# A change to a kernel

A Trainium2 kernel in raw Bass. Each change is traced through the code before it is run; then its result is given, and at the end why.

## The inputs

The reference program's inputs, by name, type and shape:

~~~text
L0_attn_x: float32 [4, 256, 256]
L0_attn_Wq: float32 [256, 256]
L0_attn_bq: float32 [256]
L0_attn_Wk: float32 [256, 256]
L0_attn_bk: float32 [256]
L0_attn_Wv: float32 [256, 256]
L0_attn_bv: float32 [256]
L0_attn_Wo: float32 [256, 256]
L0_attn_bo: float32 [256]
L0_ffn_router_weight: float32 [64, 256]
L0_ffn_gate_up_proj: float32 [64, 256, 192]
L0_ffn_down_proj: float32 [64, 96, 256]
L0_c: float32 [4, 256]
L0_wmod: float32 [256, 1536]
~~~

## The kernel

This version passes the check below. Parts that the changes do not touch are left out, as marked.

~~~python
import concourse.bass as bass
from concourse import mybir
from contextlib import ExitStack
def adaln_moe_program(nc, x, wqkvT, bias, woT, routerT, gate_up, down, cond, wmod,
                      rope, consts, token_ids, out):
    FP32, BF16, FP16 = mybir.dt.float32, mybir.dt.bfloat16, mybir.dt.float16
    I32, U32 = mybir.dt.int32, mybir.dt.uint32
    ACT, ALU, AX = mybir.ActivationFunctionType, mybir.AluOpType, mybir.AxisListType
    B, S, H = x.shape
    P = 128
    TPB = S // P
    HC = H // P
    NH = 16
    D = H // NH
    E, _, GU = gate_up.shape
    I = GU // 2
    K = 8
    CAP = 128
    TOK = B * S
    SLOTS = E * CAP
    ROW = H + 4
    NACC = 4
    ACCROWS = TOK + CAP
    EW = HC * (GU + 1) + H
    EARLY = 32
    GRP = 8
    SCALE = 1.0 / float(D) ** 0.5
    EPS = 1e-5
    FAR = -3.0e38
    BIGSLOT = 2 * SLOTS
    slot_rows = nc.dram_tensor("slot_rows", [SLOTS, ROW], FP32, kind="Internal").ap()
    sums = [nc.dram_tensor(f"sum{a}", [ACCROWS, H], FP32, kind="Internal").ap() for a in range(NACC)]
    LAST = GRP
    mod_dram = nc.dram_tensor("mod_rows", [B, 6 * H], FP32, kind="Internal").ap()
    ctx = ExitStack()
    with ctx:
        def sb(name, shape, dt=FP32):
            return ctx.enter_context(nc.sbuf_tensor(name, shape, dt))
        def sem(name):
            return ctx.enter_context(nc.semaphore(name))
        arena = sb("arena", [P, E * EW])
        x_sb = sb("x_sb", [P, B * TPB, H])
        gbB = sb("gbB", [P, B, H])
        rows = sb("rows", [P, TPB, ROW])
        cst = sb("cst", [P, 4 * P + NH + E])
        ident = cst[:, 0:P]
        tok = sb("tok", [P, B * TPB + 1], I32)
        router_sb = sb("router_sb", [P, HC, E])
        zero_row = sb("zero_row", [P, ROW])
        expert_w = arena[:, :].rearrange("p (e w) -> p e w", w=EW)
        NXE = 8
        stage = sb("stage", [P, NXE * (ROW + 1) + 2 * HC * CAP + 6 * I + 2 * CAP + NACC * H])
        def region(whole, at, limit):
            cur = [at]
            def take(shape, dt=FP32, parts=P):
                n = 1
                for d in shape:
                    n *= d
                w = n * (2 if dt in (BF16, FP16) else 4) // 4
                v = whole[0:parts, cur[0]:cur[0] + w]
                cur[0] += w
                assert cur[0] <= limit
                v = v if dt == FP32 else v.bitcast(dt)
                names = "abcde"[:len(shape)]
                if len(shape) == 1:
                    return v
                return v.rearrange("p (" + " ".join(names) + ") -> p " + " ".join(names), **dict(zip(names, shape)))
            return take
        ffn = region(stage, 0, stage.shape[1])
        xe = ffn([NXE, ROW])
        xeT = ffn([2, HC * CAP])
        tanhg = ffn([2, I])
        hid0 = ffn([2, I])
        hid = ffn([2, I])
        hidT = ffn([2, CAP], parts=I)
        gatew = ffn([NXE])
        ye = ffn([NACC, H])
        SC = TPB * S - P
        scratch = region(arena, EARLY * EW, E * EW)
        probT = scratch([2, 4 * SC])
        v_aug = scratch([TPB, NH, 32])
        qT = scratch([NH // 2, S], FP16)
        kT = scratch([NH // 2, S], FP16)
# ... lines 84 to 96 left out
        mod_sb = scratch([6 * H], parts=B)
        before = region(arena, EARLY * EW, EARLY * EW + 2 * 4 * SC)
        wmod_sb = before([HC, 6 * H])
        at = EARLY * EW + 2 * 4 * SC + TPB * NH * 32
        before = region(arena, at, at + NH * S)
        bias_p = before([3, P], BF16, parts=4 * H // P)
        at += NH * S // 2 + HC * S + TPB * H + (TPB + 1) * 2 * H + TPB * NH * 4 * D
        before = region(arena, at, at + 8 * H)
        bias_f = before([2, P], parts=4 * H // P)
        at += 2 * 512
        before = region(arena, at, at + 4 * H)
        mod_t = before([2, 2, H], parts=B)
        early = region(stage, 0, stage.shape[1])
        rope_sb = sb("rope_sb", [P, TPB, 2, D])
        ident16 = early([P], FP16)
        identb = early([P], BF16)
        maskb = early([P], BF16)
        maskTb = early([P], BF16)
        prefixb = early([P], BF16)
        onesb = early([P], BF16)
        pickb = early([NH, P], BF16)
        ones3 = early([P], BF16, parts=3)
        bias3 = early([4 * H], BF16, parts=3)
        condT = sb("condT", [P, 4, HC, B])
        modT = sb("modT", [P, 4, B])
        stats = sb("stats", [P, B * TPB, 6])
        mv1 = sb("mv1", [P, B * TPB, 2])
        rs1 = sb("rs1", [P, 4, B * TPB])
        mv2 = sb("mv2", [P, TPB, 2])
        rs2 = sb("rs2", [P, 4, TPB])
        rmax = sb("rmax", [P, TPB, NH])
        negr = early([TPB, NH])
        neg2 = early([TPB, 2, 4, NH], BF16)
        negT = early([S], BF16)
        rden = sb("rden", [P, TPB, NH])
        logit = early([TPB, E])
        logit_rep = early([TPB, E])
        top8 = sb("top8", [P, TPB, K])
        exp8 = sb("exp8", [P, TPB, K])
        sum8 = sb("sum8", [P, TPB])
        sel = early([TPB, E], BF16)
        seen = early([TPB + 1, E], BF16)
        code = early([2, TPB, E])
        code8 = sb("code8", [P, TPB, K])
        slot_idx = sb("slot_idx", [P, TPB, K], U32)
        bank = [ctx.enter_context(nc.psum_tensor(f"bank{i}", [P, 512], FP32)) for i in range(8)]
        bank16 = [b[:, :].bitcast(FP16) for b in bank]
# ... lines 144 to 149 left out
        s_w = sem("attn_weights_loaded")
        s_bias = sem("bias_loaded")
        s_b3 = sem("bias3_moved")
        s_md = sem("mod_stored")
        s_mb = sem("mod_broadcast")
        s_ew = sem("early_experts_loaded")
        s_lw = [sem(f"late_experts_loaded{n}") for n in range(2)]
        s_fill = sem("slots_filled")
        s_zero = sem("zero_row_ready")
        vch = sem("vector_chain")
        ach = sem("scalar_chain")
        gch = sem("gpsimd_chain")
        g_csts = sem("consts_converted")
# ... lines 163 to 204 left out
        a_h2T = sem("h2T_ready")
        p_log = sem("logits_in_bank")
        v_top = sem("top8_ready")
        a_sum = sem("sum8_ready")
        v_sel = sem("picks_ready")
        p_cum = sem("ranks_in_bank")
        v_rank = sem("ranks_bank_free")
        v_slot = sem("slots_ready")
        g_free = sem("rows_free")
        g_scat = sem("rows_scattered")
        g_rcol = sem("router_columns")
        xe_ld = [sem(f"slot_rows_loaded{j}") for j in range(NXE)]
        p_xeT = sem("xeT_in_bank")
        a_xeT = sem("xeT_ready")
        p_gu = sem("gate_up_in_bank")
        a_tg = sem("tanh_gate_ready")
        a_w = sem("gate_weight_ready")
        v_hid = sem("hidden_ready")
        p_hidT = sem("hiddenT_in_bank")
        a_hidT = sem("hiddenT_ready")
        p_ye = sem("expert_out_in_bank")
        v_ye = sem("expert_out_ready")
        added = [sem(f"added{a}") for a in range(NACC)]
        sum_ld = [[sem(f"sums_loaded{n}_{b}") for b in range(B)] for n in range(2)]
        v_out = sem("out_ready")
        s_out = sem("out_stored")
        groups = [[par + 8 * half + 2 * i for i in range(4)] for par in range(2) for half in range(2)]
        row0 = [64 * (g // 2) for g in range(4)]
        part = arena[:, 0:NACC * B * TPB * H].rearrange("p (n b a t h) -> p n b a t h", n=2, b=B, a=2, t=TPB)
        def sum_of(e):
            return e % NACC if e < E - LAST else e % 2
        def adds_before(e, a):
            return sum(1 for n in range(e) if sum_of(n) == a)
        ALL = range(TPB)
        def back_bank(what, alt):
            return bank[{"attT": (6, 3), "o": (7, 1), "h2T": (0, 2), "router": (7, 1)}[what][alt]]
        def tiles(ts):
            return slice(ts[0], ts[-1] + 1)
        def rope_part(t, n):
            return (rope1[:, t, n * H:(n + 1) * H].rearrange("p (h o d) -> p h o d", h=NH, o=1)
                    .broadcast_to([P, NH, 2, D]))
        block = ctx.enter_context(nc.Block())
        def linker(eng, chain):
            n = [0]
            def link(ins):
                n[0] += 1
                ins.then_inc(chain, 1)
                eng.wait_ge(chain, n[0])
            def clear():
                eng.sem_clear(chain)
                n[0] = 0
            return link, clear
        @block.sync
        def _(sp):
            wm = wmod.rearrange("(k p) n -> p k n", p=P)
            xr = x.rearrange("b (t p) h -> p (b t) h", p=P)
            sp.dma_start(condT[:, 0, :, :], cond).then_inc(s_ct, 16)
            sp.dma_start(bias_f[:, 0, :], bias).then_inc(s_bias, 16)
            sp.dma_start(x_sb[:, 0:TPB, :], xr[:, 0:TPB, :]).then_inc(s_x0, 16)
            sp.dma_start(wmod_sb[:, :, 0:2 * H], wm[:, :, 0:2 * H]).then_inc(s_m0, 16)
# ... lines 265 to 270 left out
            sp.dma_start(wo_sb, woT.rearrange("(k p) n -> p k n", p=P)).then_inc(s_w2, 16)
            sp.dma_start(router_sb[:, :, :], routerT.rearrange("(k p) n -> p k n", p=P)).then_inc(s_w2, 16)
            sp.wait_ge(g_bias, 1)
            for third in range(3):
                sp.dma_start(bias3[third:third + 1, :].rearrange("c (k n) -> c k n", n=P),
                             bias_p[:, third, :]).then_inc(s_b3, 16)
            def load_experts(e0, s):
                e1 = e0 + GRP
                for k in range(HC):
                    sp.dma_start(expert_w[:, e0:e1, k * (GU + 1):k * (GU + 1) + GU],
                                 gate_up[e0:e1, k * P:(k + 1) * P, :].rearrange("e p f -> p e f")).then_inc(s, 16)
                sp.dma_start(expert_w[0:I, e0:e1, HC * (GU + 1):EW],
                             down[e0:e1, :, :].rearrange("e i h -> i e h")).then_inc(s, 16)
            sp.wait_ge(s_zero, 1)
            def fill_slots(n):
                sp.dma_start(slot_rows[n * 1024:(n + 1) * 1024, :].rearrange("(e c) r -> c e r", c=CAP),
                             zero_row[:, None, :].broadcast_to([P, 8, ROW])).then_inc(s_fill, 16)
            for n in range(2):
                fill_slots(n)
            sp.wait_ge(v_mod, 1)
            sp.dma_start(mod_dram[:, 2 * H:], mod_sb[:, 2 * H:]).then_inc(s_md, 16)
            sp.wait_ge(s_md, 16)
            sp.dma_start(modB, mod_dram[None, :, 2 * H:5 * H].broadcast_to([P, B, 3 * H])).then_inc(s_mb, 16)
            sp.dma_start(gbB[:, :, :], mod_dram[None, :, 5 * H:6 * H].broadcast_to([P, B, H])).then_inc(s_mb, 16)
            for n in range(2, 8):
                fill_slots(n)
            for a in range(NACC):
                sp.dma_start(sums[a].rearrange("(n p) h -> p n h", p=P),
                             zero_row[:, None, 0:H].broadcast_to([P, ACCROWS // P, H])).then_inc(s_fill, 16)
            for e0 in range(0, EARLY, GRP):
                load_experts(e0, s_ew)
            def load_four(e):
                for k in range(HC):
                    sp.dma_start(expert_w[:, bass.ds(e, 4), k * (GU + 1):k * (GU + 1) + GU],
                                 gate_up[bass.ds(e, 4), k * P:(k + 1) * P, :].rearrange("e p f -> p e f")).then_inc(s_lw[1], 16)
                sp.dma_start(expert_w[0:I, bass.ds(e, 4), HC * (GU + 1):EW],
                             down[bass.ds(e, 4), :, :].rearrange("e i h -> i e h")).then_inc(s_lw[1], 16)
            sp.wait_ge(v_slot, B * TPB)
            late = list(range(EARLY, E, GRP))
            for e0 in late[:2]:
                load_experts(e0, s_lw[0])
            sp.wait_ge(g_scat, 16 * K * B * TPB)
            def load_slots(i, j, first):
                e = GRP * i + j
                if not first:
                    sp.wait_ge(added[j % NACC], 16 * (2 * i - 1 + j // NACC))
                sp.dma_start(xe[:, j, :], slot_rows.rearrange("(e c) r -> c e r", c=CAP)[:, e, :]).then_inc(xe_ld[j], 16)
            for j in range(GRP):
                load_slots(0, j, True)
            with sp.Fori(1, 3) as i:
                for j in range(GRP):
                    load_slots(i, j, False)
                    if j % 4 == 0:
                        load_four(i * GRP + j + E - EARLY // 2 - GRP)
            with sp.Fori(3, E // GRP) as i:
                for j in range(GRP):
                    load_slots(i, j, False)
            for pair in (1, 0):
                for a in (2 * pair, 2 * pair + 1):
                    sp.wait_ge(added[a], 16 * adds_before(E, a))
                for b in range(B):
                    for a in range(2):
                        sp.dma_start(part[:, pair, b, a, :, :],
                                     sums[2 * pair + a][b * S:(b + 1) * S, :].rearrange("(t p) h -> p t h", p=P)
                                     ).then_inc(sum_ld[pair][b], 16)
            for b in range(B):
                sp.wait_ge(v_out, b + 1)
                sp.dma_start(out[b].rearrange("(t p) h -> p t h", p=P), x_sb[:, bass.ts(b, TPB), :]).then_inc(s_out, 16)
            sp.wait_ge(s_out, 16 * B)
        @block.gpsimd
        def _(pool):
            link, clear = linker(pool, gch)
            nc.gpsimd.memset(ones3, 1.0)
            pool.wait_ge(s_bias, 16)
            link(nc.gpsimd.tensor_copy(bias_p[:, 0, :], bias_f[:, 0, :]))
            link(nc.gpsimd.tensor_tensor(bias_f[:, 1, :], bias_f[:, 0, :], bias_p[:, 0, :], ALU.subtract))
            link(nc.gpsimd.tensor_copy(bias_p[:, 1, :], bias_f[:, 1, :]))
            link(nc.gpsimd.tensor_tensor(bias_f[:, 0, :], bias_f[:, 1, :], bias_p[:, 1, :], ALU.subtract))
            nc.gpsimd.tensor_copy(bias_p[:, 2, :], bias_f[:, 0, :]).then_inc(g_bias, 1)
            link(nc.gpsimd.memset(zero_row[:, :], 0.0))
            pool.wait_ge(s_c, 48)
            nc.gpsimd.tensor_copy(zero_row[:, H + 2:H + 3].bitcast(I32), tok[:, B * TPB:B * TPB + 1]).then_inc(s_zero, 1)
            nc.gpsimd.memset(rows[:, :, H + 3:H + 4], 0.0).then_inc(g_free, 1)
            nc.gpsimd.tensor_copy(ident16, ident)
            nc.gpsimd.memset(v_aug, 0.0).then_inc(g_zv, 1)
            pool.wait_ge(g_zv, 1)
            nc.gpsimd.memset(v_aug[:, :, :, D:D + 1], 1.0)
            nc.gpsimd.tensor_copy(identb, ident)
            nc.gpsimd.tensor_copy(maskb, cst[:, P:2 * P]).then_inc(g_csts, 1)
            nc.gpsimd.tensor_copy(maskTb, cst[:, 2 * P:3 * P])
            nc.gpsimd.tensor_copy(prefixb, cst[:, 3 * P:4 * P])
            nc.gpsimd.memset(onesb, 1.0)
            nc.gpsimd.tensor_copy(pickb[:, :, :], cst[:, 4 * P:4 * P + NH, None].broadcast_to([P, NH, P])).then_inc(g_csts, 1)
            pool.wait_ge(s_w2, 32)
            def router_columns(e0, e1):
                for k in range(HC):
                    c = k * (GU + 1) + GU
                    nc.gpsimd.tensor_copy(expert_w[:, e0:e1, c:c + 1],
                                          router_sb[:, k, e0:e1].rearrange("p (e o) -> p e o", o=1)).then_inc(g_rcol, 1)
            router_columns(0, EARLY)
            pool.wait_ge(s_fill, 16 * (8 + NACC))
            def scatter(b):
                for t in range(TPB):
                    pool.wait_ge(v_slot, TPB * b + t + 1)
                    for k in range(K):
                        pool.indirect_dma_start(
                            slot_rows, bass.IndirectOffsetOnAxis(ap=slot_idx[:, t, k:k + 1], axis=0),
                            rows[:, t, :], None, bounds_check=SLOTS - 1, oob_is_err=False).then_inc(g_scat, 16)
            for b in range(B):
                scatter(b)
                pool.wait_ge(g_scat, 16 * K * (b + 1) * TPB)
                if b < B - 1:
                    nc.gpsimd.memset(rows[:, :, H + 3:H + 4], 0.0).then_inc(g_free, 1)
            router_columns(EARLY, E)
            def add_expert(e):
                a, j = sum_of(e), e % GRP
                pool.wait_ge(v_ye, e + 1)
                if adds_before(e, a):
                    pool.wait_ge(added[a], 16 * adds_before(e, a))
                pool.indirect_dma_start(
                    sums[a], bass.IndirectOffsetOnAxis(ap=xe[:, j, H + 2:H + 3].bitcast(U32), axis=0),
                    ye[:, j % NACC, :], None, bounds_check=ACCROWS - 1, oob_is_err=True,
                    compute_op=ALU.add).then_inc(added[a], 16)
            for e in range(E):
                add_expert(e)
        @block.scalar
        def _(act):
            link, clear = linker(act, ach)
            act.wait_ge(s_ct, 16)
            nc.scalar.activation(condT[:, 1, :, :], condT[:, 0, :, :], ACT.Tanh, scale=0.5).then_inc(a_tanh, 1)
            nc.scalar.preload_act_table_set("natural_log_exp_and_others")
            def rstd_guess(rs):
                link(nc.scalar.activation(rs[:, 1, :], rs[:, 0, :], ACT.Ln))
                return nc.scalar.activation(rs[:, 2, :], rs[:, 1, :], ACT.Exp, scale=-0.5)
            act.wait_ge(v_var1, 1)
            rstd_guess(rs1[:, :, 0:TPB]).then_inc(a_rs1, 1)
            act.wait_ge(v_modT, 1)
            def front(it):
                act.wait_ge(p_xnT, it + 1)
                for k in range(HC):
                    nc.scalar.activation(h1T[:, k, :], bank[3][:, k * S:(k + 1) * S], ACT.Identity,
                                         bias=modT[:, k, bass.ts(it, 1)], scale=modT[:, 2 + k, bass.ts(it, 1)]).then_inc(a_h1T, 1)
            def high(it, t):
                act.wait_ge(v_rope, TPB * it + t + 1)
                nc.scalar.activation(q_split[:, t, :, 0:2, :], rope_part(t, 0), ACT.Copy).then_inc(a_hi, 1)
                nc.scalar.activation(k_split[:, t, :, 0::2, :], rope_part(t, 1), ACT.Copy).then_inc(a_hi, 1)
            def softmax(b, it):
                n = 0
                for g in range(4):
                    if g >= 2:
                        act.wait_ge(p_pv, 4 * b + g - 1)
                    for part in range(3):
                        act.wait_ge(p_s2, 12 * b + n + 1)
                        dst = probT[:, g % 2, part * 512:(part + 1) * 512]
                        nc.scalar.activation(dst, bank[4 + n % 3][:, :], ACT.Exp, scale=SCALE).then_inc(a_exp, 1)
# ... lines 426 to 428 left out
                    if g >= 2:
                        half = g - 2
                        act.wait_ge(p_pv, 4 * b + 2 * half + 2)
                        nc.scalar.activation(att_sb[:, half, :], bank[7][:, :], ACT.Copy).then_inc(a_att, 1)
            def v_copy(it):
                act.wait_ge(p_qkv, TPB * (it + 1))
                nc.scalar.activation(v_aug[:, :, :, 0:D], bank[3][:, :].rearrange("p (t h d) -> p t h d", t=TPB, h=NH),
                                     ACT.Copy).then_inc(a_vaug, 1)
            def k_copy(it, t):
                act.wait_ge(p_qkT, 4 * it + 2 * t + 2)
                src = bank16[(0, 3)[t]].rearrange("p (g q) -> p g q", q=P)
                nc.scalar.activation(kT[:, :, t * P:(t + 1) * P], src, ACT.Copy).then_inc(a_kT, 1)
            def att_copy(ts, n, alt):
                act.wait_ge(p_attT, n)
                q = slice(ts[0] * P, (ts[-1] + 1) * P)
                nc.scalar.activation(attT[:, :, q], back_bank("attT", alt)[:, :].rearrange("p (k q) -> p k q", k=HC)[:, :, q],
                                     ACT.Copy).then_inc(a_attT, 1)
            def rstd(ts, n):
                act.wait_ge(v_x2, n)
                rstd_guess(rs2[:, :, tiles(ts)]).then_inc(a_rs2, 1)
            def h2_copy(ts, n, alt):
                act.wait_ge(p_h2T, n)
                q = slice(ts[0] * P, (ts[-1] + 1) * P)
                nc.scalar.activation(h2T[:, :, q], back_bank("h2T", alt)[:, :].rearrange("p (k q) -> p k q", k=HC)[:, :, q],
                                     ACT.Copy).then_inc(a_h2T, 1)
            def exp_sums(ts, n):
                act.wait_ge(v_top, n)
                for t in ts:
                    nc.scalar.activation(exp8[:, t, :], top8[:, t, :], ACT.Exp, bias=rows[:, t, H:H + 1],
                                         accum_out=sum8[:, t:t + 1]).then_inc(a_sum, 1)
            def negs(it):
                act.wait_ge(p_negT, it + 1)
                nc.scalar.activation(negT, bankb[0][:, 0:S], ACT.Copy).then_inc(a_negT, 1)
            front(0)
            act.wait_ge(v_var1, 2)
            rstd_guess(rs1[:, :, TPB:]).then_inc(a_rs1, 1)
            act.wait_ge(p_mod, 1)
            for n in range(1, 3):
                nc.scalar.activation(mod_sb[:, n * 512:(n + 1) * 512], bank[4 + n][0:B, :], ACT.Copy).then_inc(a_mod, 1)
            high(0, 0)
            high(0, 1)
            act.wait_ge(g_csts, 1)
            v_copy(0)
            k_copy(0, 0)
# ... lines 473 to 502 left out
            def expert_steps(i, j, first, last):
                s = GRP * i + j
                if not last:
                    act.wait_ge(p_xeT, s + 1)
                    if not (first and j < 2):
                        act.wait_ge(p_gu, s - 1)
                    nc.scalar.activation(xeT[:, j % 2, :], bank[j % 2][:, 0:HC * CAP], ACT.Copy).then_inc(a_xeT, 1)
                if not (first and j < 1) and not (last and j > 0):
                    q = (j - 1) % GRP
                    act.wait_ge(p_gu, s)
                    if not (first and j < 3):
                        act.wait_ge(v_hid, s - 2)
                    nc.scalar.activation(tanhg[:, q % 2, :], bank[2 + q % 2][:, 0:I], ACT.Tanh, scale=0.5).then_inc(a_tg, 1)
                    if not (first and j < GRP + 1):
                        act.wait_ge(v_ye, s - GRP)
                    nc.scalar.activation(gatew[:, q:q + 1], bank[2 + q % 2][:, GU:GU + 1], ACT.Exp,
                                         bias=xe[:, q, H:H + 1]).then_inc(a_w, 1)
                if not (first and j < 2) and not (last and j > 1):
                    q = (j - 2) % GRP
                    act.wait_ge(p_hidT, s - 1)
                    if not (first and j < 4):
                        act.wait_ge(p_ye, s - 3)
                    nc.scalar.activation(hidT[:, q % 2, :], bank[4 + q % 2][0:I, 0:CAP], ACT.Copy).then_inc(a_hidT, 1)
            for j in range(GRP):
                expert_steps(0, j, True, False)
            with act.Fori(1, E // GRP) as i:
                for j in range(GRP):
                    expert_steps(i, j, False, False)
            for j in range(3):
                expert_steps(E // GRP, j, False, True)
        @block.tensor
        def _(pe):
            mm = nc.tensor.matmul
            pe.wait_ge(v_silu, 1)
            pe.wait_ge(s_m0, 16)
            for n in range(4):
                for k in range(HC):
                    last = mm(bank[4][:, n * B:(n + 1) * B], wmod_sb[:, k, n * P:(n + 1) * P], condT[:, 3, k, :],
                              start=k == 0, stop=k == HC - 1)
            last.then_inc(p_modT, 1)
            pe.wait_ge(s_c, 48)
            def mod_rows():
                pe.wait_ge(s_m, 16)
                for n in range(1, 3):
                    for k in range(HC):
                        last = mm(bank[4 + n][0:B, :], condT[:, 3, k, :], wmod_sb[:, k, n * 512:(n + 1) * 512],
                                  start=k == 0, stop=k == HC - 1)
                last.then_inc(p_mod, 1)
            def front(it):
                pe.wait_ge(v_xn, it + 1)
                for t in range(TPB):
                    for k in range(HC):
                        last = nc.tensor.transpose(bank[3][:, k * S + t * P:k * S + (t + 1) * P],
                                                   xn[:, t, k * P:(k + 1) * P], ident)
                last.then_inc(p_xnT, 1)
            def qkv(it, t, what=(0, 1)):
                pe.wait_ge(a_h1T, HC * (it + 1))
                for n in what:
                    dst, c0, c1 = ((bank[1 + t][:, :], 0, 2 * H), (bank[3][:, t * H:(t + 1) * H], 2 * H, 3 * H))[n]
                    for k in range(HC):
                        mm(dst, h1T[:, k, t * P:(t + 1) * P], wqkv_sb[:, k, c0:c1], start=k == 0, stop=False)
                    last = mm(dst, ones3, bias3[:, c0:c1], start=False, stop=True)
                if 1 in what:
                    last.then_inc(p_qkv, 1)
# ... lines 567 to 575 left out
            def scores_for_max(it, n0, n1, b):
                if n0 == 0:
                    pe.wait_ge(v_qT, TPB * (it + 1))
                    pe.wait_ge(a_kT, TPB * (it + 1))
                for n in range(n0, n1):
                    g, part = n // 3, n % 3
                    r = slice(row0[g], row0[g] + 64)
                    heads, qt = ((groups[g], 0), (groups[g][0:2], 1), (groups[g][2:4], 1))[part]
                    bk = bank[4 + n % 3]
                    if n >= 3:
                        pe.wait_ge(v_max, 12 * it + n - 2)
                    elif b is None and n == 1:
                        pe.wait_ge(v_mod, 1)
                    w = (qt + 1) * P
                    view = bk[:, 0:len(heads) * w].rearrange("p (h k) -> p h k", k=w)
                    mm(view[:, :, w - P:w], identb, maskb[:, None, :].broadcast_to([P, len(heads), P]),
                       start=True, stop=False, skip_group_check=True)
                    for i, h in enumerate(heads):
                        last = mm(view[:, i, :], qT[r, h // 2, qt * P:(qt + 1) * P], kT[r, h // 2, 0:w],
                                  start=False, stop=i == len(heads) - 1, skip_group_check=True)
                    last.then_inc(p_s1, 1)
            def neg_transposes(it):
                pe.wait_ge(v_neg, it + 1)
                for t in range(TPB):
                    last = nc.tensor.transpose(bankb[0][:, t * P:(t + 1) * P],
                                               neg2[:, t, :, :, :].rearrange("p a c h -> p (a c h)"), identb)
                last.then_inc(p_negT, 1)
# ... lines 603 to 640 left out
            def att_transposes(b):
                pe.wait_ge(a_att, 2 * b + 2)
                for t in range(TPB):
                    for g in range(4):
                        last = nc.tensor.transpose(bank[4 + t][:, g * P:(g + 1) * P],
                                                   att_sb[:, g // 2, (g % 2) * S + t * P:(g % 2) * S + (t + 1) * P], ident)
                    last.then_inc(p_attq, 1)
# ... lines 648 to 661 left out
            def h2_transposes(ts, n, alt):
                pe.wait_ge(v_h2, n)
                for t in ts:
                    for k in range(HC):
                        last = nc.tensor.transpose(back_bank("h2T", alt)[:, k * S + t * P:k * S + (t + 1) * P],
                                                   rows[:, t, k * P:(k + 1) * P], ident)
                last.then_inc(p_h2T, 1)
            def router(ts, n, alt):
                pe.wait_ge(a_h2T, n)
                for t in ts:
                    for k in range(HC):
                        last = mm(back_bank("router", alt)[:, t * E:(t + 1) * E], h2T[:, k, t * P:(t + 1) * P],
                                  router_sb[:, k, :], start=k == 0, stop=k == HC - 1)
                last.then_inc(p_log, 1)
            def ranks(ts, n, alt):
                pe.wait_ge(v_sel, n)
                for t in ts:
                    dst = back_bank("router", alt)[:, 256 + t * E:256 + (t + 1) * E]
                    mm(dst, prefixb, sel[:, t, :], start=True, stop=False)
                    last = mm(dst, onesb, seen[:, t, :], start=False, stop=True)
                last.then_inc(p_cum, 1)
            def one_round(it, more):
# ... lines 684 to 686 left out
                att_transposes(b)
                split_transposes(it, 1)
                o_proj(b, ALL, it, 0)
                scores_for_max(it, 0, 3, b)
                if more:
                    front(it + 1)
                    qkv(it + 1, 0)
                scores_for_max(it, 3, 6, b)
                h2_transposes(ALL, it, 0)
                scores_for_max(it, 6, 9, b)
                router(ALL, it, 0)
                scores_for_max(it, 9, 10, b)
                if more:
                    qkv(it + 1, 1, (0,))
                scores_for_max(it, 10, 12, b)
                if more:
                    qkv(it + 1, 1, (1,))
                neg_transposes(it)
                ranks(ALL, it, 0)
            front(0)
            pe.wait_ge(s_w, 16)
            pe.wait_ge(s_b3, 48)
            qkv(0, 0)
            mod_rows()
            qkv(0, 1)
            pe.wait_ge(s_w2, 32)
            pe.wait_ge(g_csts, 1)
# ... lines 714 to 722 left out
            neg_transposes(0)
            with pe.Fori(1, B - 1) as it:
                one_round(it, True)
            one_round(B - 1, False)
            attend(B - 1)
            att_transposes(B - 1)
            for t in ALL:
                o_proj(B - 1, (t,), B + t, t)
            for t in ALL:
                h2_transposes((t,), B + t, t)
                router((t,), B + t, t)
            for t in ALL:
                ranks((t,), B + t, t)
            pe.wait_ge(v_slot, TPB * B)
            pe.wait_ge(g_rcol, HC)
            pe.wait_ge(s_ew, 16 * 3 * EARLY // GRP)
            def expert_steps(i, j, first, last_):
                s = GRP * i + j
                if not last_:
                    pe.wait_ge(xe_ld[j], 16 * i + 16)
                    if not (first and j < 2):
                        pe.wait_ge(a_xeT, s - 1)
                    for k in range(HC):
                        last = nc.tensor.transpose(bank[j % 2][:, k * CAP:(k + 1) * CAP], xe[:, j, k * P:(k + 1) * P], ident)
                    last.then_inc(p_xeT, 1)
                if not (first and j < 1) and not (last_ and j > 0):
                    q = (j - 1) % GRP
                    pe.wait_ge(a_xeT, s)
                    if not (first and j < 3):
                        pe.wait_ge(v_hid, s - 2)
                        pe.wait_ge(a_w, s - 2)
                    for k in range(HC):
                        last = mm(bank[2 + q % 2][:, 0:GU + 1], xeT[:, q % 2, k * CAP:(k + 1) * CAP],
                                  expert_w[:, s - 1, k * (GU + 1):(k + 1) * (GU + 1)], start=k == 0, stop=k == HC - 1)
                    last.then_inc(p_gu, 1)
                if not (first and j < 2) and not (last_ and j > 1):
                    q = (j - 2) % GRP
                    pe.wait_ge(v_hid, s - 1)
                    if not (first and j < 4):
                        pe.wait_ge(a_hidT, s - 3)
                    nc.tensor.transpose(bank[4 + q % 2][0:I, 0:CAP], hid[:, q % 2, :], ident).then_inc(p_hidT, 1)
                if not (first and j < 3):
                    q = (j - 3) % GRP
                    pe.wait_ge(a_hidT, s - 2)
                    if not (first and j < 5):
                        pe.wait_ge(v_ye, s - 4)
                    mm(bank[6 + q % 2][:, 0:H], hidT[:, q % 2, :], expert_w[0:I, s - 3, HC * (GU + 1):EW],
                       start=True, stop=True).then_inc(p_ye, 1)
            for j in range(GRP):
                expert_steps(0, j, True, False)
            with pe.Fori(1, EARLY // GRP) as i:
                for j in range(GRP):
                    expert_steps(i, j, False, False)
            pe.wait_ge(g_rcol, 2 * HC)
            half = (E - EARLY) // GRP // 2
            for n in range(2):
                pe.wait_ge(s_lw[n], 16 * 3 * half * (1, 2)[n])
                with pe.Fori(EARLY // GRP + n * half, EARLY // GRP + (n + 1) * half) as i:
                    for j in range(GRP):
                        expert_steps(i, j, False, False)
            for j in range(3):
                expert_steps(E // GRP, j, False, True)
        @block.vector
        def _(dve):
            link, clear = linker(dve, vch)
            V = nc.vector
            dve.wait_ge(a_tanh, 1)
            link(V.scalar_tensor_tensor(condT[:, 2, :, :], condT[:, 1, :, :], 1.0, condT[:, 0, :, :], ALU.add, ALU.mult))
            V.tensor_scalar(condT[:, 3, :, :], condT[:, 2, :, :], 0.5, None, ALU.mult).then_inc(v_silu, 1)
            def statistics(n0, n1):
                for n in range(n0, n1):
                    link(V.bn_stats(stats[:, n, :], x_sb[:, n, :]))
                for n in range(n0, n1):
                    link(V.bn_aggr(mv1[:, n, :], stats[:, n, :]))
                V.tensor_scalar(rs1[:, 0, n0:n1], mv1[:, n0:n1, 1], EPS, None, ALU.add).then_inc(v_var1, 1)
            def refine(rs):
                link(V.tensor_tensor(rs[:, 1, :], rs[:, 2, :], rs[:, 2, :], ALU.mult))
                link(V.tensor_tensor(rs[:, 1, :], rs[:, 1, :], rs[:, 0, :], ALU.mult))
                link(V.tensor_scalar(rs[:, 1, :], rs[:, 1, :], -0.5, 1.5, ALU.mult, ALU.add))
                link(V.tensor_tensor(rs[:, 3, :], rs[:, 1, :], rs[:, 2, :], ALU.mult))
# ... lines 803 to 810 left out
            def modulation_rows():
                dve.wait_ge(a_mod, 2)
                link(V.tensor_scalar(mod_sb[:, 4 * H:5 * H], mod_sb[:, 4 * H:5 * H], 1.0, None, ALU.add))
                g = mod_sb[:, 2 * H:].rearrange("p (n h) -> p n h", h=H)[:, 0::3, :]
                link(V.tensor_scalar(mod_t[:, 0, :, :], g, 0.0, 2.0, ALU.is_ge, ALU.mult))
                link(V.tensor_scalar(mod_t[:, 0, :, :], mod_t[:, 0, :, :], 1.0, None, ALU.subtract))
                link(V.scalar_tensor_tensor(mod_t[:, 1, :, :], g, -1.0, g, ALU.mult, ALU.max))
                V.scalar_tensor_tensor(g, mod_t[:, 1, :, :], 0.25, mod_t[:, 0, :, :], ALU.max, ALU.mult).then_inc(v_mod, 1)
# ... lines 819 to 842 left out
            def low(it, t):
                dve.wait_ge(a_hi, 2 * (TPB * it + t + 1))
                link(V.tensor_tensor(q_split[:, t, :, 2:4, :], rope_part(t, 0), q_split[:, t, :, 0:2, :], ALU.subtract))
                V.tensor_tensor(k_split[:, t, :, 1::2, :], rope_part(t, 1), k_split[:, t, :, 0::2, :],
                                ALU.subtract).then_inc(v_split, 1)
            def q_copy(it, t):
                dve.wait_ge(p_qkT, 4 * it + 2 * t + 1)
                src = bank16[(1, 2)[t]].rearrange("p (g q) -> p g q", q=P)
                V.tensor_copy(qT[:, :, t * P:(t + 1) * P], src).then_inc(v_qT, 1)
# ... lines 852 to 860 left out
            def split_maxima(it):
                dve.wait_ge(v_max, 12 * (it + 1))
                neg = negr[:, :, None, :].broadcast_to([P, TPB, 2, NH])
                link(V.tensor_scalar(negr[:, :, :], rmax[:, :, :], -1.0, None, ALU.mult))
                link(V.tensor_copy(neg2[:, :, :, 0, :], neg))
                V.tensor_tensor(neg2[:, :, :, 1, :], neg, neg2[:, :, :, 0, :], ALU.subtract).then_inc(v_neg, 1)
# ... lines 867 to 914 left out
            def slots(b, ts, n, alt):
                a = tiles(ts)
                dve.wait_ge(p_cum, n)
                rank = back_bank("router", alt)[:, 256:256 + TPB * E].rearrange("p (t e) -> p t e", t=TPB)[:, a, :]
                link(V.scalar_tensor_tensor(code[:, 0, a, :], rank, float(CAP), sel[:, a, :], ALU.is_le, ALU.mult))
                base = cst[:, None, 4 * P + NH:4 * P + NH + E].broadcast_to([P, len(ts), E])
                V.scalar_tensor_tensor(code[:, 1, a, :], rank, -1.0, base, ALU.mult, ALU.add).then_inc(v_rank, 1)
                dve.wait_ge(v_rank, n + 1)
                link(V.tensor_tensor(code[:, 0, a, :], code[:, 0, a, :], code[:, 1, a, :], ALU.mult))
                if len(ts) == TPB:
                    link(V.tensor_tensor(seen[:, 0, :], seen[:, TPB - 1, :], sel[:, TPB - 1, :], ALU.add))
                for t in ts:
                    link(V.max(code8[:, t, :], code[:, 0, t, :]))
                dve.wait_ge(a_sum, TPB * b + ts[-1] + 1)
                link(V.reciprocal(rows[:, a, H + 1], sum8[:, a]))
                link(V.tensor_copy(rows[:, a, H + 2:H + 3].bitcast(I32),
                                   tok[:, bass.ds(TPB * b + ts[0], len(ts))].rearrange("p (t o) -> p t o", o=1)))
                for t in ts:
                    V.tensor_scalar(slot_idx[:, t, :], code8[:, t, :], -1.0, float(BIGSLOT), ALU.mult, ALU.add).then_inc(v_slot, 1)
            def n_chain():
                return chain_count[0]
            chain_count = [0]
            plain_link, plain_clear = link, clear
            def link(ins):
                chain_count[0] += 1
                plain_link(ins)
            def clear():
                chain_count[0] = 0
                plain_clear()
            r2 = rope2.rearrange("p (t h) -> p t h", t=TPB)
            def mrow(b, n, ts):
                return modB[:, bass.ts(b, 1), n * H:(n + 1) * H].broadcast_to([P, len(ts), H])
# ... lines 947 to 965 left out
            def one_round(it, more):
# ... lines 967 to 983 left out
                slots(b, ALL, it, 0)
            with dve.Fori(1, B - 1) as it:
                clear()
                one_round(it, True)
            clear()
            one_round(B - 1, False)
            clear()
            attention_out(B - 1)
# ... lines 992 to 995 left out
            hidden_rows(B - 1, (1,), B + 1)
            slots(B - 1, (0,), B, 0)
            picks((1,), B + 1, 1)
            slots(B - 1, (1,), B + 1, 1)
            def expert_steps(i, j, first, last_):
                s = GRP * i + j
                if not (first and j < 1) and not (last_ and j > 0):
                    q = (j - 1) % GRP
                    gu = bank[2 + q % 2]
                    dve.wait_ge(a_w, s)
                    if not (first and j < 3):
                        dve.wait_ge(p_hidT, s - 2)
                    link(V.scalar_tensor_tensor(hid0[:, q % 2, :], tanhg[:, q % 2, :], 1.0, gu[:, 0:I], ALU.add, ALU.mult))
                    V.scalar_tensor_tensor(hid[:, q % 2, :], hid0[:, q % 2, :], 0.5, gu[:, I:GU],
                                           ALU.mult, ALU.mult).then_inc(v_hid, 1)
                if not (first and j < 3):
                    q = (j - 3) % GRP
                    dve.wait_ge(p_ye, s - 2)
                    dve.wait_ge(a_w, s - 2)
                    if not (first and j < 3 + NACC):
                        if isinstance(i, int) and GRP * i + j - 3 - NACC >= E - LAST:
                            before = GRP * i + j - 3 - NACC
                            dve.wait_ge(added[sum_of(before)], 16 * adds_before(before + 1, sum_of(before)))
                        else:
                            dve.wait_ge(added[q % NACC], 16 * (2 * i + (-1 if j < 3 else (j - 3) // NACC)))
                    V.tensor_scalar(ye[:, q % NACC, :], bank[6 + q % 2][:, 0:H], gatew[:, q:q + 1], xe[:, q, H + 1:H + 2],
                                    ALU.mult, ALU.mult).then_inc(v_ye, 1)
            clear()
            for j in range(GRP):
                expert_steps(0, j, True, False)
            with dve.Fori(1, E // GRP - 1) as i:
                clear()
                for j in range(GRP):
                    expert_steps(i, j, False, False)
            clear()
            def gated(b, pair):
                dve.wait_ge(sum_ld[pair][b], 32)
                ts = slice(TPB * b, TPB * b + TPB)
                s0, s1 = part[:, pair, b, 0, :, :], part[:, pair, b, 1, :, :]
                link(V.tensor_tensor(s0, s0, s1, ALU.add))
                link(V.tensor_tensor(s0, s0, gbB[:, b:b + 1, :].broadcast_to([P, TPB, H]), ALU.mult))
                return V.tensor_tensor(x_sb[:, ts, :], x_sb[:, ts, :], s0, ALU.add)
            for j in range(GRP):
                expert_steps(E // GRP - 1, j, False, False)
            link(gated(0, 1))
            for j in range(3):
# ... lines 1042 to 1046 left out
def kernel(**inputs):
# ... lines 1048 to 1052 left out
    B, S, H = a["attn_x"].shape
    D, P, E, CAP = 16, 128, a["ffn_router_weight"].shape[0], 128
    half = D // 2
# ... lines 1056 to 1086 left out
    args = [nc.dram_tensor(f"in_{n}", v.shape, mybir.dt.from_np(v.dtype), kind="ExternalInput").ap()
            for n, v in arrays.items()]
    args.append(nc.dram_tensor("out_y", (B, S, H), mybir.dt.float32, kind="ExternalOutput").ap())
# ... lines 1090 to 1093 left out
~~~

## The check

Each version is built for the chip and then run in the instruction-level simulator with its race detector on. The run must end, and the outputs must be finite and agree with the reference within bounds. A version can fail by a data race, a semaphore race, a deadlock, NaN or inf, wrong values, a read of memory that it has not written, or a refusal by the build. The simulator fills memory that was never written with NaN and refuses most reads of bytes that still belong to an earlier tile.

## Change 1, to the kernel above

~~~diff
--- before.py
+++ after.py
@@ -49,7 +49,7 @@
         zero_row = sb("zero_row", [P, ROW])
         expert_w = arena[:, :].rearrange("p (e w) -> p e w", w=EW)
         NXE = 8
-        stage = sb("stage", [P, NXE * (ROW + 1) + 2 * HC * CAP + 6 * I + 2 * CAP + NACC * H])
+        stage = sb("stage", [P, NXE * (ROW + 5) + 2 * HC * CAP + 6 * I + 2 * CAP + NACC * H])
         def region(whole, at, limit):
             cur = [at]
             def take(shape, dt=FP32, parts=P):
@@ -74,6 +74,7 @@
         hid = ffn([2, I])
         hidT = ffn([2, CAP], parts=I)
         gatew = ffn([NXE])
+        meta = ffn([NXE, 4])
         ye = ffn([NACC, H])
         SC = TPB * S - P
         scratch = region(arena, EARLY * EW, E * EW)
@@ -153,7 +154,7 @@
         s_md = sem("mod_stored")
         s_mb = sem("mod_broadcast")
         s_ew = sem("early_experts_loaded")
-        s_lw = [sem(f"late_experts_loaded{n}") for n in range(2)]
+        s_lw = [sem(f"late_experts_loaded{n}") for n in range(3)]
         s_fill = sem("slots_filled")
         s_zero = sem("zero_row_ready")
         vch = sem("vector_chain")
@@ -208,12 +209,14 @@
         a_sum = sem("sum8_ready")
         v_sel = sem("picks_ready")
         p_cum = sem("ranks_in_bank")
+        v_ones = sem("ones_ready")
         v_rank = sem("ranks_bank_free")
         v_slot = sem("slots_ready")
         g_free = sem("rows_free")
         g_scat = sem("rows_scattered")
         g_rcol = sem("router_columns")
         xe_ld = [sem(f"slot_rows_loaded{j}") for j in range(NXE)]
+        v_meta = sem("meta_copied")
         p_xeT = sem("xeT_in_bank")
         a_xeT = sem("xeT_ready")
         p_gu = sem("gate_up_in_bank")
@@ -274,13 +277,13 @@
             for third in range(3):
                 sp.dma_start(bias3[third:third + 1, :].rearrange("c (k n) -> c k n", n=P),
                              bias_p[:, third, :]).then_inc(s_b3, 16)
-            def load_experts(e0, s):
-                e1 = e0 + GRP
+            def load_experts(e0, n, s):
+                some = bass.ds(e0, n)
                 for k in range(HC):
-                    sp.dma_start(expert_w[:, e0:e1, k * (GU + 1):k * (GU + 1) + GU],
-                                 gate_up[e0:e1, k * P:(k + 1) * P, :].rearrange("e p f -> p e f")).then_inc(s, 16)
-                sp.dma_start(expert_w[0:I, e0:e1, HC * (GU + 1):EW],
-                             down[e0:e1, :, :].rearrange("e i h -> i e h")).then_inc(s, 16)
+                    sp.dma_start(expert_w[:, some, k * (GU + 1):k * (GU + 1) + GU],
+                                 gate_up[some, k * P:(k + 1) * P, :].rearrange("e p f -> p e f")).then_inc(s, 16)
+                sp.dma_start(expert_w[0:I, some, HC * (GU + 1):EW],
+                             down[some, :, :].rearrange("e i h -> i e h")).then_inc(s, 16)
             sp.wait_ge(s_zero, 1)
             def fill_slots(n):
                 sp.dma_start(slot_rows[n * 1024:(n + 1) * 1024, :].rearrange("(e c) r -> c e r", c=CAP),
@@ -298,33 +301,29 @@
                 sp.dma_start(sums[a].rearrange("(n p) h -> p n h", p=P),
                              zero_row[:, None, 0:H].broadcast_to([P, ACCROWS // P, H])).then_inc(s_fill, 16)
             for e0 in range(0, EARLY, GRP):
-                load_experts(e0, s_ew)
-            def load_four(e):
-                for k in range(HC):
-                    sp.dma_start(expert_w[:, bass.ds(e, 4), k * (GU + 1):k * (GU + 1) + GU],
-                                 gate_up[bass.ds(e, 4), k * P:(k + 1) * P, :].rearrange("e p f -> p e f")).then_inc(s_lw[1], 16)
-                sp.dma_start(expert_w[0:I, bass.ds(e, 4), HC * (GU + 1):EW],
-                             down[bass.ds(e, 4), :, :].rearrange("e i h -> i e h")).then_inc(s_lw[1], 16)
+                load_experts(e0, GRP, s_ew)
             sp.wait_ge(v_slot, B * TPB)
-            late = list(range(EARLY, E, GRP))
-            for e0 in late[:2]:
-                load_experts(e0, s_lw[0])
+            load_experts(EARLY, GRP, s_lw[0])
+            load_experts(EARLY + GRP, GRP // 2, s_lw[0])
             sp.wait_ge(g_scat, 16 * K * B * TPB)
             def load_slots(i, j, first):
                 e = GRP * i + j
                 if not first:
-                    sp.wait_ge(added[j % NACC], 16 * (2 * i - 1 + j // NACC))
+                    sp.wait_ge(v_meta, e - GRP + 1)
+                    sp.wait_ge(p_xeT, e - GRP + 1)
                 sp.dma_start(xe[:, j, :], slot_rows.rearrange("(e c) r -> c e r", c=CAP)[:, e, :]).then_inc(xe_ld[j], 16)
             for j in range(GRP):
                 load_slots(0, j, True)
-            with sp.Fori(1, 3) as i:
+            def load_eight(i, s, weights):
                 for j in range(GRP):
                     load_slots(i, j, False)
-                    if j % 4 == 0:
-                        load_four(i * GRP + j + E - EARLY // 2 - GRP)
-            with sp.Fori(3, E // GRP) as i:
-                for j in range(GRP):
-                    load_slots(i, j, False)
+                    if weights and j % 4 == 0:
+                        load_experts(EARLY + GRP // 2 + 4 * i + j // 2, 2, s)
+            load_eight(1, s_lw[1], True)
+            with sp.Fori(2, 6) as i:
+                load_eight(i, s_lw[2], True)
+            with sp.Fori(6, E // GRP) as i:
+                load_eight(i, None, False)
             for pair in (1, 0):
                 for a in (2 * pair, 2 * pair + 1):
                     sp.wait_ge(added[a], 16 * adds_before(E, a))
@@ -359,7 +358,6 @@
             nc.gpsimd.tensor_copy(maskb, cst[:, P:2 * P]).then_inc(g_csts, 1)
             nc.gpsimd.tensor_copy(maskTb, cst[:, 2 * P:3 * P])
             nc.gpsimd.tensor_copy(prefixb, cst[:, 3 * P:4 * P])
-            nc.gpsimd.memset(onesb, 1.0)
             nc.gpsimd.tensor_copy(pickb[:, :, :], cst[:, 4 * P:4 * P + NH, None].broadcast_to([P, NH, P])).then_inc(g_csts, 1)
             pool.wait_ge(s_w2, 32)
             def router_columns(e0, e1):
@@ -388,7 +386,7 @@
                 if adds_before(e, a):
                     pool.wait_ge(added[a], 16 * adds_before(e, a))
                 pool.indirect_dma_start(
-                    sums[a], bass.IndirectOffsetOnAxis(ap=xe[:, j, H + 2:H + 3].bitcast(U32), axis=0),
+                    sums[a], bass.IndirectOffsetOnAxis(ap=meta[:, j, 2:3].bitcast(U32), axis=0),
                     ye[:, j % NACC, :], None, bounds_check=ACCROWS - 1, oob_is_err=True,
                     compute_op=ALU.add).then_inc(added[a], 16)
             for e in range(E):
@@ -510,13 +508,14 @@
                 if not (first and j < 1) and not (last and j > 0):
                     q = (j - 1) % GRP
                     act.wait_ge(p_gu, s)
+                    act.wait_ge(v_meta, s)
                     if not (first and j < 3):
                         act.wait_ge(v_hid, s - 2)
                     nc.scalar.activation(tanhg[:, q % 2, :], bank[2 + q % 2][:, 0:I], ACT.Tanh, scale=0.5).then_inc(a_tg, 1)
                     if not (first and j < GRP + 1):
                         act.wait_ge(v_ye, s - GRP)
                     nc.scalar.activation(gatew[:, q:q + 1], bank[2 + q % 2][:, GU:GU + 1], ACT.Exp,
-                                         bias=xe[:, q, H:H + 1]).then_inc(a_w, 1)
+                                         bias=meta[:, q, 0:1]).then_inc(a_w, 1)
                 if not (first and j < 2) and not (last and j > 1):
                     q = (j - 2) % GRP
                     act.wait_ge(p_hidT, s - 1)
@@ -533,6 +532,11 @@
         @block.tensor
         def _(pe):
             mm = nc.tensor.matmul
+            def keep_warm(n):
+                for _ in range(n):
+                    mm(bank[0][:, :], onesb, onesb[:, None, :].broadcast_to([P, 4, P]), start=True, stop=True)
+            pe.wait_ge(v_ones, 1)
+            keep_warm(13)
             pe.wait_ge(v_silu, 1)
             pe.wait_ge(s_m0, 16)
             for n in range(4):
@@ -540,6 +544,7 @@
                     last = mm(bank[4][:, n * B:(n + 1) * B], wmod_sb[:, k, n * P:(n + 1) * P], condT[:, 3, k, :],
                               start=k == 0, stop=k == HC - 1)
             last.then_inc(p_modT, 1)
+            keep_warm(6)
             pe.wait_ge(s_c, 48)
             def mod_rows():
                 pe.wait_ge(s_m, 16)
@@ -690,8 +695,10 @@
                 scores_for_max(it, 0, 3, b)
                 if more:
                     front(it + 1)
+                    keep_warm(3)
                     qkv(it + 1, 0)
                 scores_for_max(it, 3, 6, b)
+                keep_warm(4)
                 h2_transposes(ALL, it, 0)
                 scores_for_max(it, 6, 9, b)
                 router(ALL, it, 0)
@@ -704,6 +711,7 @@
                 neg_transposes(it)
                 ranks(ALL, it, 0)
             front(0)
+            keep_warm(10)
             pe.wait_ge(s_w, 16)
             pe.wait_ge(s_b3, 48)
             qkv(0, 0)
@@ -734,6 +742,8 @@
             for t in ALL:
                 ranks((t,), B + t, t)
             pe.wait_ge(v_slot, TPB * B)
+            pe.wait_ge(g_scat, 16 * (K * B * TPB - 2))
+            keep_warm(10)
             pe.wait_ge(g_rcol, HC)
             pe.wait_ge(s_ew, 16 * 3 * EARLY // GRP)
             def expert_steps(i, j, first, last_):
@@ -775,17 +785,22 @@
                     expert_steps(i, j, False, False)
             pe.wait_ge(g_rcol, 2 * HC)
             half = (E - EARLY) // GRP // 2
-            for n in range(2):
-                pe.wait_ge(s_lw[n], 16 * 3 * half * (1, 2)[n])
-                with pe.Fori(EARLY // GRP + n * half, EARLY // GRP + (n + 1) * half) as i:
-                    for j in range(GRP):
-                        expert_steps(i, j, False, False)
+            pe.wait_ge(s_lw[0], 16 * 3 * 2)
+            pe.wait_ge(s_lw[1], 16 * 3 * 2)
+            with pe.Fori(EARLY // GRP, EARLY // GRP + half) as i:
+                for j in range(GRP):
+                    expert_steps(i, j, False, False)
+            pe.wait_ge(s_lw[2], 16 * 3 * 2 * 4)
+            with pe.Fori(EARLY // GRP + half, E // GRP) as i:
+                for j in range(GRP):
+                    expert_steps(i, j, False, False)
             for j in range(3):
                 expert_steps(E // GRP, j, False, True)
         @block.vector
         def _(dve):
             link, clear = linker(dve, vch)
             V = nc.vector
+            V.memset(onesb, 1.0).then_inc(v_ones, 1)
             dve.wait_ge(a_tanh, 1)
             link(V.scalar_tensor_tensor(condT[:, 2, :, :], condT[:, 1, :, :], 1.0, condT[:, 0, :, :], ALU.add, ALU.mult))
             V.tensor_scalar(condT[:, 3, :, :], condT[:, 2, :, :], 0.5, None, ALU.mult).then_inc(v_silu, 1)
@@ -999,6 +1014,11 @@
             slots(B - 1, (1,), B + 1, 1)
             def expert_steps(i, j, first, last_):
                 s = GRP * i + j
+                if not last_:
+                    dve.wait_ge(xe_ld[j], 16 * i + 16)
+                    if not first:
+                        dve.wait_ge(added[j % NACC], 16 * (2 * i - 1 + j // NACC))
+                    V.tensor_copy(meta[:, j, 0:3], xe[:, j, H:H + 3]).then_inc(v_meta, 1)
                 if not (first and j < 1) and not (last_ and j > 0):
                     q = (j - 1) % GRP
                     gu = bank[2 + q % 2]
@@ -1018,7 +1038,7 @@
                             dve.wait_ge(added[sum_of(before)], 16 * adds_before(before + 1, sum_of(before)))
                         else:
                             dve.wait_ge(added[q % NACC], 16 * (2 * i + (-1 if j < 3 else (j - 3) // NACC)))
-                    V.tensor_scalar(ye[:, q % NACC, :], bank[6 + q % 2][:, 0:H], gatew[:, q:q + 1], xe[:, q, H + 1:H + 2],
+                    V.tensor_scalar(ye[:, q % NACC, :], bank[6 + q % 2][:, 0:H], gatew[:, q:q + 1], meta[:, q, 1:2],
                                     ALU.mult, ALU.mult).then_inc(v_ye, 1)
             clear()
             for j in range(GRP):
~~~

### Trace

1. Diff in order.
 - `stage` grows by 4*NXE words, and `meta = ffn([NXE, 4])` sits between `gatew` and `ye`.
 - `s_lw` gets a third semaphore; `v_ones` and `v_meta` are new.
 - SP: `load_experts(e0, n, s)` replaces `load_four`. The first late loads are 8 + 4 experts, the rest go in pairs inside `load_eight`. `load_slots` waits on `v_meta` and `p_xeT` instead of `added`.
 - Pool: the `onesb` memset is removed; the scatter-add index comes from `meta[:, j, 2:3]`.
 - ACT: waits `v_meta`; bias from `meta[:, q, 0:1]`.
 - PE: `keep_warm` matmuls write bank[0] from `onesb`; there is a new wait on `g_scat`; the waits on `s_lw` are reshaped.
 - DVE: `onesb` memset; one `meta` copy per expert; the `ye` scale comes from `meta`.

2. Shapes. `fill_slots` covers 8 blocks of 1024 slots and CAP is 128, so E = 64. The bank slicing (`bank[3][:, k * S:(k + 1) * S]`, `bank[1 + t]` holding 2*H columns) fits H = 256, S = 256, HC = 2, TPB = 2. ROW = 260. The growth is 32 words, 128 bytes per partition, equal to what `meta` takes. The SBUF total cannot be formed, and the growth is small.

3. Does `meta` hold written bytes under each read? DVE waits `xe_ld[j]` at 16*i + 16, copies columns H to H+2 and increments `v_meta`. ACT for expert s-1 waits `v_meta` >= s, which is that copy. DVE reads `meta[:, q, 1:2]` for expert s-3 after `dve.wait_ge(a_w, s - 2)`, which follows ACT's `v_meta` wait, so the same-engine read after write has a semaphore path. Pool reads column 2 after `v_ye`. All three closed.

4. Can `meta[j]` be overwritten under the Pool DMA? For i = 1, j = 0, DVE waits `added[0]` >= 16, expert 0's add. For i = 1, j = 4: 16*(2-1+1) = 32, expert 4's add. For i = 7, j = 7: 16*14 on `added[3]`; experts 3, 7, ..., 55 are 14 adds, the last being expert 55, the previous holder of slot 7. The counts match. Expert s-8's `v_ye` comes at DVE step s-5, so this wait makes no cycle.

5. Can `xe[j]` be reloaded too soon? The remaining readers are the PE transposes and the DVE copy. For e = 8, SP waits `v_meta` >= 1 and `p_xeT` >= 1, both after expert 0's reads. PE and DVE have both passed their `xe_ld[0]` wait before the next increment. Closed by those two waits.

6. Bank[0] under `keep_warm`. In `one_round`, `scores_for_max(it, 0, 3, b)` waits `a_kT` at TPB*(it+1), so the ACT copy out of bank[0] is finished. The h2T reader of the earlier round is finished by the `a_h2T` wait in `router`. The order after `negs` depends on lines that are left out. At the end both `a_h2T` waits precede. At the start bank[0] has no printed reader. The output is 512 fp32 columns, one bank. `v_ones` orders the DVE memset before the first read.

7. `onesb` lives in `stage`. The early region gives 64 words each to `ident16`, `identb`, `maskb`, `maskTb` and `prefixb`, so `onesb` is words 320 to 384. In the ffn layout `xe[:, 1, :]` is words 260 to 520. They share bytes. Previously the last reader of `onesb` was `ranks`, followed by `p_cum`, then `v_slot`, which SP waits on. Now `pe.wait_ge(g_scat, 16 * (K * B * TPB - 2))` is followed by `keep_warm(10)`, which reads `onesb` as both operands.

8. Does anything hold SP back? SP waits `g_scat` >= 16*K*B*TPB, then issues `load_slots(0, 0, True)` and `load_slots(0, 1, True)` with no further wait. None of the ten matmuls increments a semaphore, and SP takes nothing from PE before `p_xeT` at its second eight. So the DMA write of `xe[:, 1, :]` and the PE reads of `onesb` are unordered. The ten matmuls of 512 columns take over 2 us warm and about 4 us cold, while only 32 of the 1024 increments may remain. This is a race.

9. The same PE wait is a partial count on a semaphore with up to 16 scatters in flight in the last batch. The Trainium skill's DMA page says two in-flight DMAs sharing a semaphore can fill an intermediate count in different ways. Nothing but warm-up depends on it, but different increments can meet it; this is a possible semaphore race.

10. Late weights. First SP loads experts 32 to 39 and 40 to 43 on `s_lw[0]`, six DMAs, matching PE's 96. `load_eight(1)` then calls `load_experts(EARLY + GRP // 2 + 4 * i + j // 2, 2, s)`. At i = 1, j = 0 that is 32+4+4 = 40; at j = 4 it is 42. Middle trip i = 3: 48 and 50. Last trip i = 5: 56 and 58, ending at expert 59.

11. Two results follow. Experts 40 to 43 are written twice: once under `s_lw[0]`, again under `s_lw[1]`. SP never waits on `s_lw[0]`, and PE reaches its `s_lw[0]` wait only after the experts of its first four groups. The skill's DMA page says that two DMAs through one queue or engine are not ordered. The two writes carry equal data. Second, experts 60 to 63 are never loaded, yet PE reads `expert_w[:, 60, ...]`. Those bytes hold attention scratch or were never written, so wrong values or the refusal of a read of memory that was never written would follow much later.

12. Do the counts hang? `s_lw[1]` receives 2 calls of 3 DMAs = 96, and PE waits 16*3*2 = 96. `s_lw[2]` receives 4 trips of 2 calls of 3 = 384, and PE waits 384. No hang. `v_meta` reaches 64 and SP needs at most 56.

13. Weighing. Unordered accesses exist on every schedule: `onesb` against `xe[:, 1, :]` at the handover. The missing experts 60 to 63 matter only at the end. The partial `g_scat` wait could be named first as a semaphore race, but less surely. The forecast is a data race; if the detector took this pair as ordered, bad values from the unloaded experts would still be expected.

Verdict before the run: it fails with a data race (chance of passing: 3 in 100).

### Result

The version failed with a semaphore race.

~~~text
SemaphoreRace: PE (I-2456) waits for semaphore $172 rows_scattered >= 992, which can be met by Pool (I-621) (incremented it to 784), Pool (I-624) (incremented it to 800), Pool (I-627) (incremented it to 816), Pool (I-630) (incremented it to 832), Pool (I-633) (incremented it to 848), Pool (I-636) (incremented it to 864), Pool (I-639) (incremented it to 880), Pool (I-642) (incremented it to 896), Pool (I-646) (incremented it to 912), Pool (I-649) (incremented it to 928), Pool (I-652) (incremented it to 944), Pool (I-655) (incremented it to 960), Pool (I-658) (incremented it to 976), Pool (I-661) (incremented it to 992) and also by Pool (I-627) (incremented it to 816), Pool (I-630) (incremented it to 832), Pool (I-633) (incremented it to 848), Pool (I-636) (incremented it to 864), Pool (I-639) (incremented it to 880), Pool (I-642) (incremented it to 896), Pool (I-646) (incremented it to 91
~~~

## Trying a fix

Step 9 found it: PE's wait for `rows_scattered >= 992` is `16 * (64 - 2)`. Pool's last batch, in flight together, raises 768 to 1024, so different scatters can meet it. The repair takes the full count, 1024; `onesb` (steps 7, 8) and the late weights (steps 10, 11) are mended too.

~~~diff
--- before.py
+++ after.py
@@ -115,5 +115,5 @@
         maskTb = early([P], BF16)
         prefixb = early([P], BF16)
-        onesb = early([P], BF16)
+        onesb = sb("onesb", [P, P], BF16)[:, :]
         pickb = early([NH, P], BF16)
         ones3 = early([P], BF16, parts=3)
@@ -319,5 +319,5 @@
                     load_slots(i, j, False)
                     if weights and j % 4 == 0:
-                        load_experts(EARLY + GRP // 2 + 4 * i + j // 2, 2, s)
+                        load_experts(EARLY + GRP + 4 * i + j // 2, 2, s)
             load_eight(1, s_lw[1], True)
             with sp.Fori(2, 6) as i:
@@ -743,5 +743,5 @@
                 ranks((t,), B + t, t)
             pe.wait_ge(v_slot, TPB * B)
-            pe.wait_ge(g_scat, 16 * (K * B * TPB - 2))
+            pe.wait_ge(g_scat, 16 * K * B * TPB)
             keep_warm(10)
             pe.wait_ge(g_rcol, HC)
~~~

At 1024 every scatter is counted and none can follow. `onesb` outside `stage` shares no bytes with `xe`, so `keep_warm(10)` may overlap the slot loads. The pairs now start at 44 and end with 62 and 63, each expert once, with unchanged counts of 96, 96 and 384. The cost is 256 bytes per partition, against an SBUF total that cannot be formed; later early tiles move down 64 words. A pass is likely. Chance of passing: 85 in 100.

The patched version passed the check.

The pass confirms the three hunks together: the full count of 1024 cures the ambiguous wait. Neither the `onesb` move nor the new expert offset was run alone, so no run shows that either is needed; the patched version was not run on a chip. It gives up starting `keep_warm(10)` while the last two scatters may still be running. All ten matmuls stay, and the printed lines show no other partial count on `rows_scattered`.

## Why change 1 failed

A wait for a count that needs increments of DMAs in flight is safe only if each increment that it did not count is ordered after it, or after the increments that it counted; settled from the tools' source. Before the change both printed `g_scat` waits, Pool's per batch and SP's, took full counts. For this wait only the checker objects: the warm-up reads `onesb` and writes bank[0], neither touched by a scatter.

The trace in hindsight. Step 9 found the place and named up to 16 scatters in flight, but did not set the fourteen needed against the sixteen outstanding, and called it "a possible semaphore race". Step 13 ranked it "less surely" than the unordered accesses. That assumed a partial count matters only if data depends on it, or only on some schedules. Its ambiguity is structural. It is also met first, because PE can pass at 992, before the warm-up reads, and SP starts `load_slots` only at 1024.

The `onesb` overlap of steps 7 and 8 recounts correctly, and so do the experts loaded twice and the experts never loaded of steps 10 and 11. How the checker would report any of these alone was not run. The double write of experts 40 to 43 carries equal data, so it would not by itself give wrong values, unlike the missing experts 60 to 63. Steps 10 to 12 did not note a further effect of the same offset: experts 44 to 47 arrive under `s_lw[2]`, while PE reads the `gate_up` weights of 44 to 46 in its first late loop, whose `s_lw` waits are on `s_lw[0]` and `s_lw[1]` alone. With the new offset they arrive under `s_lw[1]`. The patched version has none of these faults.

To carry over. When a change adds a wait on a semaphore raised by several DMAs that may be in flight together, count the increments outstanding at that point: if the threshold needs some of them but fewer than all, and nothing orders the rest after the wait or after those it counts, treat the wait itself as a certain semaphore race under this check, even when no data depends on it.
